# A change to a kernel

A Trainium2 kernel in raw Bass. Each change is traced through the code before it is run; then its result is given, and at the end why.

## The inputs

From the reference program:

~~~python
kernel_name = 'mk_pixart_seq_d2_seqx_r4_7b0447'
~~~

The reference program's inputs, by name, type and shape:

~~~text
x: float32 [8, 112, 256]
ctx_1024: float32 [8, 375, 256]
cond_1024: float32 [8, 256]
L0_xcond_Wq: float32 [256, 256]
L0_xcond_bq: float32 [256]
L0_xcond_Wkv: float32 [256, 512]
L0_xcond_bkv: float32 [512]
L0_xcond_Wp: float32 [256, 256]
L0_xcond_bp: float32 [256]
L0_xcond_Wss_q: float32 [256, 512]
L0_xcond_bss_q: float32 [512]
L0_xcond_Wss_kv: float32 [256, 512]
L0_xcond_bss_kv: float32 [512]
L1_xcond_ada_w: float32 [256, 1536]
L1_xcond_ada_b: float32 [1536]
L1_xcond_qkv_w: float32 [256, 768]
L1_xcond_qkv_b: float32 [768]
L1_xcond_self_o_w: float32 [256, 256]
L1_xcond_self_o_b: float32 [256]
L1_xcond_norm2_g: float32 [256]
L1_xcond_norm2_b: float32 [256]
L1_xcond_q_w: float32 [256, 256]
L1_xcond_q_b: float32 [256]
L1_xcond_kv_w: float32 [256, 512]
L1_xcond_kv_b: float32 [512]
L1_xcond_cross_o_w: float32 [256, 256]
L1_xcond_cross_o_b: float32 [256]
L1_xcond_mlp_w1: float32 [256, 1024]
L1_xcond_mlp_b1: float32 [1024]
L1_xcond_mlp_w2: float32 [1024, 256]
L1_xcond_mlp_b2: float32 [256]
~~~

## The kernel

This version passes the check below. Parts that the changes do not touch are left out, as marked.

~~~python
from contextlib import ExitStack
import numpy as np
import concourse.bass as bass
from concourse import mybir
F32 = mybir.dt.float32
BF16 = mybir.dt.bfloat16
ALU = mybir.AluOpType
ACT = mybir.ActivationFunctionType
AX_X = mybir.AxisListType.X
P = 128
B, T, L, C = 8, 112, 375, 256
H, D = 16, 16
CH = C // P
# ... lines 14 to 17 left out
KT = L // NT
# ... lines 19 to 21 left out
TERMS_K = [0, 1, 0, 1, 2, 0]
TERMS_Q = [0, 0, 1, 1, 0, 2]
NTERM = 6
DEEP = NTERM * D
AUG = DEEP + 3
QP = H * 2 * T + P - T
KW = H * L + 4
KRING = 3
# ... lines 30 to 32 left out
SEQ = ([(0, b) for b in range(6)] + [(1, 0), (1, 1), (0, 6), (1, 2), (1, 3), (0, 7)]
# ... lines 34 to 40 left out
def cross(i):
    return layer(i) != 1
def steps(i):
    return 12 if cross(i) else 4
def place(h):
    return h % HC * CH + h // HC
UNIT0 = [sum(steps(j) for j in range(i)) for i in range(NA + 1)]
CROSS = [i for i in range(NA) if cross(i)]
# ... lines 49 to 55 stand in the diff
def cross_start(ci):
    return START[CROSS[ci]] if ci >= 0 else {-1: 4, -2: 1, -3: 0}[ci]
LOAD = [0.0] * (END + 40)
TASKS = {}
def put(g, *task, cost=0.0):
    TASKS.setdefault(g, []).append(task)
    LOAD[g] += cost
    return g
def lightest(lo, hi, cost, *task):
    g = min(range(lo, hi + 1), key=lambda g: (LOAD[g] + 0.02 * (g - lo), g))
# ... lines 66 to 72 stand in the diff
    if cross(i):
        VALUES_AT[i] = [[START[i] + 4, START[i] + 7, START[i] + 10, end + 1][u // 3] for u in range(12)]
# ... lines 75 to 120 stand in the diff
        g = NORM_AT[lay, b] = TAIL_AT[i][2] + 1
        if lay < 3 and b % 2 == 0:
            g = NORM_AT[lay, b] = max(g, TAIL_AT[POS[lay - 1, b + 1]][2] - 2)
        if lay == 3 and b >= 6:
            X_AT[lay, b] = END
# ... lines 126 to 143 stand in the diff
for g in sorted(FILLS):
    for f in FILLS[g]:
        FILL_NO[f] = len(FILL_NO)
# ... lines 147 to 167 left out
SP_AT, SP_LOAD, SP_WANTS, ISSUED = {}, [0] * (END + 40), [], {}
def put_sp(g, *what, n=2):
    SP_AT.setdefault(g, []).append(what)
    SP_LOAD[g] += n
def spread_sp(g, *what):
    for part in range(3):
        while g >= PRE and SP_LOAD[g] >= 2:
            g += 1
        put_sp(g, *what, part)
    ISSUED[what] = g
# ... lines 178 to 184 stand in the diff
for g, key in sorted(SP_WANTS, key=lambda w: (w[0], len(w[1]))):
    spread_sp(g, "K" if len(key) == 1 else "J", key)
for g in SP_AT:
# ... lines 188 to 190 left out
    for g, cost in ((CHAIN_AT[i], 0.9), (N_AT[i], 0.2), (TAIL_AT[i][0], 0.7), (TAIL_AT[i][2], 0.45)):
# ... lines 192 to 195 left out
for ci in range(NC):
    for g in K_AT[ci]:
        BUSY[g] += 0.6
    if 2 <= ci < B:
        for g in STATS_AT[ci]:
            BUSY[g] += 0.45
        BUSY[XNC_AT[ci]] += 1.0
# ... lines 203 to 209 stand in the diff
        continue
# ... lines 211 to 221 stand in the diff
                                                       + 0.3 * max(0, chosen.count(g) - 1) + 0.2 * (g == last) + 0.005 * (g - first)))
        chosen.append(g)
        LOAD[g] += pe
        BUSY[g] += cost
    MAX_AT[i] = sorted(chosen)
MAXES, MAX_NO = invert(MAX_AT, True), {}
# ... lines 228 to 231 left out
MODS = [1.0, 0.0, 1.0, 0.0, 0.0, 1.0, 0.0, 1.0]
# ... lines 233 to 236 left out
def wait(eng, sem, count):
    if count > 0:
        eng.wait_ge(sem, count)
class Shared:
    pass
class Semaphores:
    def __init__(self, nc):
        self.nc, self.all = nc, []
    def new(self, name):
        self.all.append(self.nc.alloc_semaphore(name))
# ... lines 247 to 249 left out
    def __exit__(self, *_):
        self.nc.clear_and_free_semaphores(self.all)
        self.nc.all_engine_barrier()
def chunks(w):
    return w.rearrange("(k p) n -> p k n", p=P)
def allocate(nc, ctx):
    sh = Shared()
    def sb(name, shape, dt=F32):
        return ctx.enter_context(nc.sbuf_tensor(name, shape, dt))
    bank = [ctx.enter_context(nc.psum_tensor(f"bank{i}", [P, 512], F32)) for i in range(8)]
    sh.score, sh.score_t, sh.pv, sh.cx, sh.tb = bank[0:2], bank[2:4], bank[4], bank[5:7], bank[7]
    sh.ident, sh.ident_bf = sb("ident", [P, P]), sb("ident_bf", [P, P], BF16)
    sh.x = sb("x_tokens", [T, B, C])
    sh.ctx = [sb(f"ctx_tokens{r}", [KT, NT, C]) for r in range(2)]
    sh.ctx_stats, sh.ctx_mv, sh.ctx_rstd = (sb("ctx_stats", [KT, 2, NT, 6]), sb("ctx_mv", [KT, 2, NT, 2]), sb("ctx_rstd", [KT, 2, NT]))
    sh.ct = [sb(f"ctx_t{i}", [P, CH, L]) for i in range(2)]
    sh.wq = [sb("wq0", [P, CH, C]), sb("wqkv1", [P, CH, 3 * C])]
    sh.wq.append(sh.wq[0])
    sh.wkv = [sb("wkv0", [P, CH, 2 * C]), None, sb("wkv2", [P, CH, 2 * C])]
    sh.wo = [sb(f"wo{i}", [P, CH, C]) for i in range(3)]
    z = sb("late_space", [P, CH * 2 * HID + CH * B * T])
    sh.wss = z[:, 0:CH * 4 * C].rearrange("p (g k n) -> p g k n", g=2, k=CH)
    sh.wada = z[:, CH * 4 * C:CH * 10 * C].rearrange("p (k n) -> p k n", k=CH)
    sh.w1 = z[:, 0:CH * HID].rearrange("p (k n) -> p k n", k=CH)
    sh.w2 = z[:, CH * HID:2 * CH * HID].rearrange("p (k n) -> p k n", n=C)
    sh.xtm = z[:, 2 * CH * HID:].rearrange("p (k n) -> p k n", k=CH)
    q_space, k_space = sb("q_stack", [P, B // 2, QP], BF16), sb("k_self_stack", [P, 2, QP], BF16)
    sh.q_all, sh.k_self = q_space[0:AUG], k_space[0:AUG]
    q_words = q_space[:, :, :].rearrange("p b n -> p (b n)").bitcast(F32)
    k_words = k_space[:, :, :].rearrange("p b n -> p (b n)").bitcast(F32)
    sh.hid = [q_words[:, i * QP // 2:i * QP // 2 + NH * 2 * T].rearrange("p (m n) -> p m n", m=NH) for i in range(2)]
    sh.stage = [k_words[:, i * CH * C:(i + 1) * CH * C].rearrange("p (k n) -> p k n", k=CH) for i in range(4)]
    sh.stage += [z[:, i * CH * C:(i + 1) * CH * C].rearrange("p (k n) -> p k n", k=CH) for i in range(2)]
    sh.gate_m = k_words[0:T, 0:B * C].rearrange("t (b c) -> t b c", b=B)
    sh.yg = k_words[0:T, B * C:B * C + 2 * C].rearrange("t (b c) -> t b c", b=2)
    sh.gate_s = sb("gate_self", [T, 4, C])
    sh.bgate, sh.gates = sh.gate_s[0:B, 0:2, :], sh.gate_s[0:B, 2:4, :]
    sh.k_st = [sb(f"k_stack{i}", [AUG, KW], BF16) for i in range(KRING)]
    sh.kp = [sb(f"k_parts{i}", [P, 3, CH, L], BF16) for i in range(2)]
    sh.kr = sb("k_rest", [P, CH, L])
    sh.v_sb = [sb(f"v_tokens{i}", [P, NT, H, D + 1]) for i in range(2)]
    sh.v_self = sb("v_self", [T, 4, H, D + 1])
    sh.prob = [sb(f"prob{i}", [P, GH * T]) for i in range(NPROB)]
    sh.mod = sb("mod", [P, 8, CH, B])
    sh.bmod = sb("bmod", [P, 8, CH])
    sh.qkb = sb("bias_heads", [P, 6, CH])
    sh.g2, sh.b2 = sb("norm2_g", [P, CH]), sb("norm2_b", [P, CH])
    sh.bhid = sb("bias_hidden", [P, NH])
    sh.bv = sb("bias_values", [P, 3, CH])
    sh.bvw = sb("bias_values_wide", [P, CH, T])
    sh.bo = sb("bias_rows", [T, 4, C])
    sh.silu_t = sb("silu_t", [P, CH, B])
    sh.exp_t, sh.den_t = (sb(n, [P, CH, B]) for n in ("exp_t", "den_t"))
    sh.cond_t = sh.tb[:, 0:CH * B].rearrange("p (k b) -> p k b", k=CH)
    sh.st, sh.mv, sh.rstd = sb("x_stats", [T, 2, 6]), sb("x_mv", [T, 2, 2]), sb("x_rstd", [T, 2])
    sh.half, sh.veps, sh.ctx_veps = sb("half", [P, NT]), sb("x_veps", [T, 1]), sb("ctx_veps", [KT, NT])
    sh.pause = sb("pause", [T, 1])
    sh.xn = [sb(f"x_norm{i}", [T, C]) for i in range(3)]
    sh.xt = [sb(f"x_t{i}", [P, CH, 2 * T]) for i in range(2)]
    sh.full = sb("job_full", [P, CH, 2 * T])
    sh.rest = sb("job_rest", [P, CH, 2 * T])
    sh.part = [sb(f"job_part{i}", [P, 3, CH, 2 * T], BF16) for i in range(2)]
    sh.nmax = [sb(f"nmax{i}", [T, H]) for i in range(NMAX)]
    sh.nrest, sh.nparts = sb("nrest", [T, H]), sb("nparts", [T, 3, H], BF16)
    sh.nm_t = [sb(f"nm_t{i}", [3 * H, T], BF16) for i in range(2)]
    sh.pv_sb = sb("pv_sb", [P, NG * T])
    sh.rden, sh.on, sh.ot = sb("rden", [T, H]), sb("on", [T, C]), sb("ot", [P, CH, T])
    sh.bog = sb("bog", [T, C])
    sh.gated, sh.cond = z[0:T, CH * 2 * HID + CH * B * T - C:], z[0:B, CH * 2 * HID + CH * B * T - 2 * C:CH * 2 * HID + CH * B * T - C]
    return sh
def signals(sems):
    sg = Shared()
    sg.cond_in = sems.new("cond_in")
    sg.cond_psum = sems.new("cond_psum")
    sg.bmod_in = sems.new("bmod_in")
    sg.qkb0_in = sems.new("qkb0_in")
    sg.k_first_in = sems.new("k_first_in")
    sg.job_second_in = sems.new("job_second_in")
    sg.small_in = sems.new("small_in")
    sg.x_in0 = sems.new("x_in0")
    sg.x_in1 = sems.new("x_in1")
    sg.wss_kv_in = sems.new("wss_kv_in")
    sg.wss_q_in = sems.new("wss_q_in")
    sg.wada_in = sems.new("wada_in")
    sg.wlate_in = sems.new("wlate_in")
    sg.ada_in = sems.new("ada_in")
    sg.mlp_in = sems.new("mlp_in")
    sg.brow_in = sems.new("brow_in")
    sg.gate_dram = sems.new("gate_dram")
    sg.gate_m_in = sems.new("gate_m_in")
    sg.zeroed = sems.new("zeroed")
    sg.ident_set = sems.new("ident_set")
    sg.pads_set = sems.new("pads_set")
    sg.ones_set = sems.new("ones_set")
    sg.kself_set = sems.new("kself_set")
    sg.pv_zero = sems.new("pv_zero")
    sg.exp0 = sems.new("exp0")
    sg.silu_step = sems.new("silu_step")
    sg.silu_psum = sems.new("silu_psum")
    sg.silu_t_done = sems.new("silu_t_done")
    sg.mod_kv_psum = sems.new("mod_kv_psum")
    sg.mod_q_psum = sems.new("mod_q_psum")
    sg.mod_kv = sems.new("mod_kv")
    sg.mod_q = sems.new("mod_q")
    sg.mod_ada = sems.new("mod_ada")
    sg.bvw_done = sems.new("bvw_done")
    sg.bo_done = sems.new("bo_done")
    sg.gates_done = sems.new("gates_done")
# ... lines 358 to 399 left out
    sg.stage_in = [sems.new(f"stage_in{i}") for i in range(6)]
    sg.q0_ordered, sg.k0_ordered, sg.late_ordered = sems.new("q0_ordered"), sems.new("k0_ordered"), sems.new("late_ordered")
# ... lines 402 to 404 left out
def wait_filled(eng, sg, fill):
    eng.wait_ge(sg.fill_psum, FILL_NO[fill] + 1)
def wait_read(eng, sg, fill):
    n = FILL_NO[fill]
    eng.wait_ge(sg.fill_free[n % 2], n // 2 + 1)
# ... lines 410 to 413 left out
def by_dimension(w, c, at):
    return w[:, c, at:at + C].rearrange("p (m d h) -> p m d h", m=CH, h=HC)
# ... lines 416 to 419 left out
def by_head(w, c):
    return w[:, c, :].rearrange("p (m h d) -> p m d h", m=CH, d=D)
def tensor_program(pe, sh, sg):
# ... lines 423 to 429 left out
    def modulation(g, weights_in, psum):
        pe.wait_ge(weights_in, 16)
        for m in range(2):
            for k in range(CH):
                o = (m * CH + k) * B
                for kk in range(CH):
                    last = pe.matmul(sh.score[g][:, o:o + B], sh.wss[:, g, kk, m * C + k * P:m * C + (k + 1) * P],
                                     sh.silu_t[:, kk, :], start=kk == 0, stop=kk == CH - 1)
        last.then_inc(psum, 1)
    def scores_t(i, u):
        n, b = UNIT0[i] + u, batch(i)
        g, t = (u // NT, u % NT) if cross(i) else (u, 0)
# ... lines 442 to 448 stand in the diff
        for j in range(GH):
            h = g * GH + j
            o = at_place(place(h), b)
            at = place(h) * L + t * KT
            keys = sh.k_st[CIDX[i] % KRING][:, at:at + P] if cross(i) else sh.k_self[:, b // 2 % 2, o:o + P]
            last = pe.matmul(sh.score_t[n % 2][:, j * T:(j + 1) * T], keys, sh.q_all[:, b // 2, o:o + T], start=True, stop=True)
        last.then_inc(sg.st_psum, 1)
    def scores(i, k):
        n, b = MAX_NO[i, k], batch(i)
        if k == 0:
            if i == 0:
                pe.wait_ge(sg.pads_set, KRING + 1)
                pe.wait_ge(sg.mod_q, 4)
            j = JOB_NO["Q", pair_of(SEQ[i]), 0]
            pe.wait_ge(sg.job_in[j % 2], 16 * NTERM * (j // 2 + 1))
            if i == 1:
                pe.wait_ge(sg.job_second_in, 16 * NTERM)
            if not cross(i):
                j = JOB_NO["KS", pair_of(SEQ[i]), 0]
                pe.wait_ge(sg.job_in[j % 2], 16 * NTERM * (j // 2 + 1))
            if i == 0:
                pe.wait_ge(sg.k_first_in, 16 * NTERM)
            elif cross(i):
                pe.wait_ge(sg.k_in[CIDX[i] % KRING], 16 * NTERM * (CIDX[i] // KRING + 1))
        if i == 0 and k == HC:
            pe.wait_ge(sg.k_in[0], 16 * NTERM)
# ... lines 475 to 486 left out
    def values(i, u):
        n, b = UNIT0[i] + u, batch(i)
        g, t = (u // NT, u % NT) if cross(i) else (u, 0)
        rows = KT if cross(i) else T
        if u == 0:
# ... lines 492 to 498 stand in the diff
            else:
                wait_read(pe, sg, ("VS", SEQ[i], 0))
        pe.wait_ge(sg.exp_done, n + 1)
        for j in range(GH):
            h = g * GH + j
            v = sh.v_sb[CIDX[i] % 2][0:rows, t, h, :] if cross(i) else sh.v_self[:, b % 4, h, :]
            last = pe.matmul(sh.pv[32 * j:32 * j + D + 1, g * T:(g + 1) * T], v, sh.prob[n % NPROB][0:rows, j * T:(j + 1) * T],
                             start=t == 0, stop=t == (NT - 1 if cross(i) else 0))
        last.then_inc(sg.pv_psum, 1)
# ... lines 508 to 526 left out
    def fill(f):
        kind, i, n = f
        no, cx = FILL_NO[f], bank_of(sh, f)
# ... lines 530 to 538 left out
        elif kind == "K":
            w = sh.wkv[0 if i < B else 2]
            if n == 0:
                wait_read(pe, sg, ("T", i, 0))
                wait_read(pe, sg, ("T", i, 1))
                if i == 0:
                    pe.wait_ge(sg.k0_ordered, CH)
# ... lines 546 to 559 left out
        elif kind in ("Q", "KS"):
            lay, b = i
            wait_read(pe, sg, ("X", i, 0))
            wait_read(pe, sg, ("X", (lay, b + 1), 0))
# ... lines 564 to 574 left out
        elif kind == "VS":
            wait_read(pe, sg, ("X", i, 0))
            if i == (1, 0):
                pe.wait_ge(sg.wv_in[1], 16)
            for c in range(CH):
                last = pe.matmul(cx[0:T, 0:C], sh.xt[PAIR_NO[pair_of(i)] % 2][:, c, i[1] % 2 * T:(i[1] % 2 + 1) * T], sh.wq[1][:, c, 2 * C:3 * C], start=c == 0, stop=c == CH - 1)
        elif kind == "N":
            pe.wait_ge(sg.nm_step, 4 * (i + 1))
            if i == 0:
                pe.wait_ge(sg.ident_set, 2)
# ... lines 585 to 593 stand in the diff
                            last = pe.matmul(cx[:, o:o + B], sh.wada[:, kk, ADA_PART[m] + k * P:ADA_PART[m] + (k + 1) * P],
                                             sh.silu_t[:, kk, :], start=kk == 0, stop=kk == CH - 1)
            else:
# ... lines 597 to 614 left out
    def second_matmuls(p):
        for j in range(2):
# ... lines 617 to 620 left out
                last = pe.matmul((sh.pv, sh.tb)[j][0:T, 0:C], sh.hid[p % 2][:, m, j * T:(j + 1) * T], sh.w2[:, m, :],
                                 start=m == 0, stop=m == NH - 1)
# ... lines 623 to 631 stand in the diff
            fill(f)
        for i, k in MAXES.get(g, [])[:1]:
            scores(i, k)
        for i, k in TAILS.get(g, []):
# ... lines 636 to 647 left out
    for b in range(2):
        wait_read(pe, sg, ("X", (3, b), 0))
# ... lines 650 to 656 left out
    for b in range(2, 4):
        wait_read(pe, sg, ("X", (3, b), 0))
# ... lines 659 to 661 left out
    for b in range(4, 6):
        wait_read(pe, sg, ("X", (3, b), 0))
    first_matmuls(2, 0, 8)
    second_matmuls(1)
    for b in range(6, 8):
        wait_read(pe, sg, ("X", (3, b), 0))
# ... lines 668 to 670 left out
def x_modulation(sh, p, c):
    lay, b = p
# ... lines 673 to 676 left out
def scalar_program(act, sh, sg, ins):
    def exponential(i, u):
        n = UNIT0[i] + u
        rows = KT if cross(i) else T
# ... lines 681 to 690 left out
    def read(f):
        kind, i, n = f
        cx, free = bank_of(sh, f), free_of(sg, f)
# ... lines 694 to 720 left out
        elif kind == "X" and (0, 1) < i < (3, 6):
            wait_filled(act, sg, f)
            lay, b = i
# ... lines 724 to 746 left out
        elif kind == "VS":
# ... lines 748 to 750 left out
            act.activation(sh.v_self[:, i[1] % 4, :, 0:D], cx[0:T, 0:C].rearrange("p (h d) -> p h d", d=D), ACT.Copy).then_inc(free, 1)
# ... lines 752 to 759 left out
    def load_weight(i, what):
        if what == "wo":
            act.dma_start(sh.wo[i][:, :, :], chunks(ins[("L0_xcond_Wp", "L1_xcond_self_o_w", "L1_xcond_cross_o_w")[i]])).then_inc(sg.wo_in[i], 16)
        elif what == "stage":
# ... lines 764 to 766 left out
            act.dma_start(sh.stage[i], chunks(ins[name])[:, :, at:at + C]).then_inc(sg.stage_in[i], 16)
        elif what == "wv":
            if i == 1:
                act.dma_start(sh.wq[1][:, :, 2 * C:], chunks(ins["L1_xcond_qkv_w"])[:, :, 2 * C:]).then_inc(sg.wv_in[i], 16)
            else:
                act.dma_start(sh.wkv[2][:, :, C:], chunks(ins["L1_xcond_kv_w"])[:, :, C:]).then_inc(sg.wv_in[i], 16)
# ... lines 773 to 777 left out
            else:
                act.dma_start(sh.w2, ins["L1_xcond_mlp_w2"].rearrange("(k p) n -> p k n", p=P)).then_inc(sg.mlp_in, 16)
# ... lines 780 to 791 stand in the diff
    for n in range(2):
        load_head_bias(act, sh, sg, ins, n)
    act.wait_ge(sg.stage_in[0], 16)
    for c in range(CH):
        act.activation(by_dimension(sh.wq[0], c, 0), by_head(sh.stage[0], c), ACT.Copy).then_inc(sg.q0_ordered, 1)
    for g in range(END):
        if g in STEP_OF:
            i, u = STEP_OF[g]
            exponential(i, u)
            if i > 0 and u == 2:
# ... lines 802 to 816 stand in the diff
        if g in context_at:
            load_context(context_at[g])
# ... lines 819 to 824 left out
def first_small_loads(act, sh, sg, ins):
    act.dma_start(sh.cond[:, :], ins["cond_1024"]).then_inc(sg.cond_in, 16)
    with sh.nc.allow_non_contiguous_dma(reason="the biases of the modulation, a few KB"):
        act.dma_start(sh.bmod[:, 2:4, :], ins["L0_xcond_bss_kv"].rearrange("(m k p) -> p m k", k=CH, p=P)).then_inc(sg.bmod_in, 16)
        act.dma_start(sh.bmod[:, 0:2, :], ins["L0_xcond_bss_q"].rearrange("(m k p) -> p m k", k=CH, p=P)).then_inc(sg.bmod_in, 16)
def load_head_bias(act, sh, sg, ins, n):
    v, at = [(ins["L0_xcond_bq"], 0), (ins["L0_xcond_bkv"], 0), (ins["L1_xcond_qkv_b"], 0),
             (ins["L1_xcond_qkv_b"], C), (ins["L1_xcond_q_b"], 0), (ins["L1_xcond_kv_b"], 0)][n]
    rows = v[at:at + C].rearrange("(k h d) -> k d h", k=CH, d=D)
    with sh.nc.allow_non_contiguous_dma(reason="biases, a few KB in all"):
        for k in range(CH):
            act.dma_start(sh.qkb[:, n, k:k + 1], rows[k]).then_inc(sg.qkb0_in if n < 2 else sg.small_in, 16)
def load_norm2(act, sh, sg, ins):
# ... lines 838 to 850 stand in the diff
        for g, at in enumerate(ADA_GATE):
            sp.dma_start(sh.bgate[:, g, :], ins["L1_xcond_ada_b"][at:at + C].partition_broadcast(B)).then_inc(sg.ada_in, 16)
def vector_program(dve, sh, sg):
    def silu():
        dve.wait_ge(sg.exp0, 1)
        dve.tensor_scalar(sh.den_t[:, :, :], sh.exp_t[:, :, :], 1.0, None, ALU.add).then_inc(sg.silu_step, 1)
# ... lines 857 to 860 left out
    def modulation(m0, bank, psum, done):
        dve.wait_ge(sg.bmod_in, 16 * 2)
        dve.wait_ge(psum, 1)
        for m in range(2):
            for k in range(CH):
                o = (m * CH + k) * B
                dve.tensor_scalar(sh.mod[:, m0 + m, k, :], bank[:, o:o + B], sh.bmod[:, m0 + m, k:k + 1], MODS[m0 + m],
                                  ALU.add, ALU.add).then_inc(done, 1)
# ... lines 869 to 886 left out
    def norm_context(ci):
        dve.wait_ge(sg.cst_rstd, ci + 1)
        for t in range(NT):
            dve.tensor_scalar(sh.ctx[ci % 2][:, t, :], sh.ctx[ci % 2][:, t, :], sh.ctx_mv[:, ci % 2, t, 0:1], sh.ctx_rstd[:, ci % 2, t:t + 1],
                              ALU.subtract, ALU.mult).then_inc(sg.xnc_done, 1)
    def norm_stats(p):
        lay, b = p
        n = NORM_NO[p]
        if lay == 0:
            dve.wait_ge(sg.x_in0 if b < 2 else sg.x_in1, 16)
        else:
            dve.wait_ge(sg.x_done, POS[lay - 1, b] + 1)
        dve.bn_stats(sh.st[:, n % 2, :], sh.x[:, b, :]).then_inc(sg.xn_stats, 1)
        dve.wait_ge(sg.xn_stats, n + 1)
        wait(dve, sg.xn_done, n - 1)
        dve.bn_aggr(sh.mv[:, n % 2, :], sh.st[:, n % 2, :]).then_inc(sg.xn_aggr, 1)
    def norm(p):
        lay, b = p
# ... lines 905 to 918 left out
    def chain(i):
        nmax = sh.nmax[i % NMAX]
        dve.wait_ge(sg.max_done, max(MAX_NO[i, k] for k in range(H if cross(i) else 4)) + 1)
# ... lines 922 to 930 left out
    def tail(i, step):
        if step == 0:
# ... lines 933 to 936 left out
            dve.tensor_tensor(sh.on[:, :].rearrange("t (h d) -> t h d", d=D), tp[:, :, 0:D],
                              sh.rden[:, :].rearrange("t (h o) -> t h o", o=1).broadcast_to([T, H, D]), ALU.mult).then_inc(sg.on_done, 1)
        elif step == 2:
# ... lines 940 to 942 left out
            if cross(i):
                dve.tensor_tensor(xb, sh.tb[0:T, 0:C], xb, ALU.add).then_inc(sg.x_done, 1)
            else:
                dve.tensor_tensor(sh.gated[:, :], sh.tb[0:T, 0:C], sh.gate_s[:, batch(i) % 4, :], ALU.mult).then_inc(sg.gated_done, 1)
                dve.wait_ge(sg.gated_done, SELF_NO[i] + 1)
                dve.tensor_tensor(xb, sh.gated[:, :], xb, ALU.add).then_inc(sg.x_done, 1)
    def read_n(i):
# ... lines 950 to 952 left out
        dve.tensor_copy(sh.nm_t[i % 2][:, :], bank_of(sh, f)[0:3 * H, 0:T // 2].bitcast(BF16)).then_inc(free_of(sg, f), 1)
    def read(f):
        kind, i, n = f
        cx, free = bank_of(sh, f), free_of(sg, f)
        if kind == "K":
            dve.wait_ge(sg.kp0_done, CH * i + n + 1)
            wait(dve, sg.split[n], i)
            dve.scalar_tensor_tensor(sh.kr[:, n, :], cx[:, 0:L], sh.qkb[:, 2 * (0 if i < B else 2) + 1, n:n + 1], sh.kp[i % 2][:, 0, n, :],
# ... lines 961 to 977 stand in the diff
                    dve.tensor_tensor(sh.gates[:, g, :], cx[0:B, g * C:(g + 1) * C], sh.bgate[:, g, :], ALU.add).then_inc(sg.gates_done, 1)
                dve.wait_ge(sg.gates_done, 2)
                dve.memset(sh.pause[:, :], 0.0).then_inc(free, 1)
        elif kind == "B":
            wait_filled(dve, sg, f)
            dve.tensor_tensor(sh.bo[:, i, :], cx[0:T, 0:C], sh.bo[:, i, :], ALU.add).then_inc(free, 1)
# ... lines 984 to 991 left out
    def finish(p):
        for j in range(2):
# ... lines 994 to 999 left out
            dve.tensor_tensor(sh.x[:, b, :], sh.yg[:, j, :], sh.x[:, b, :], ALU.add).then_inc(sg.y_step, 1)
    def split_first_job():
        f = JOBS[0]
        part = sh.part[0]
        wait_read(dve, sg, f)
        dve.tensor_copy(part[:, 0, :, :], sh.full[:, :, :]).then_inc(sg.job_step, 1)
        dve.wait_ge(sg.job_step, 1)
        dve.tensor_tensor(sh.rest[:, :, :], sh.full[:, :, :], part[:, 0, :, :], ALU.subtract).then_inc(sg.job_step, 1)
        dve.wait_ge(sg.job_step, 2)
        dve.tensor_copy(part[:, 1, :, :], sh.rest[:, :, :]).then_inc(sg.job_step, 1)
        dve.wait_ge(sg.job_step, 3)
# ... lines 1011 to 1034 stand in the diff
                read_n(f[1])
        for i in CHAINS.get(g, []):
            chain(i)
        for i, k in MAXES.get(g, [])[:1]:
            maximum(i, k)
        for f in FILLS.get(g, []):
# ... lines 1041 to 1048 stand in the diff
        for p in NORMS.get(g - 3, []):
            if NORM_NO[p] >= 2:
                norm(p)
        for i, k in MAXES.get(g, [])[1:]:
# ... lines 1053 to 1072 left out
def gpsimd_program(pool, sh, sg):
# ... lines 1074 to 1081 left out
    def pads():
        for s in range(KRING):
            pool.memset(sh.k_st[s][0:DEEP, H * L:], 0.0).then_inc(sg.pads_set, 1)
        pool.memset(sh.q_all[0:DEEP, :, 2 * H * T:], 0.0).then_inc(sg.pads_set, 1)
# ... lines 1086 to 1097 stand in the diff
    def self_constants():
        pool.wait_ge(sg.late_ordered, 2 * CH)
        pool.wait_ge(sg.bvw_done, 2)
        pool.memset(sh.k_self[DEEP:AUG].rearrange("p b n -> p (b n)").bitcast(F32), BF_ONES).then_inc(sg.kself_set, 1)
        pool.wait_ge(sg.kself_set, 1)
        pool.memset(sh.k_self[0:DEEP, :, 2 * H * T:], 0.0).then_inc(sg.kself_set, 1)
    def wide_bias(i):
        if i == 0:
            pool.wait_ge(sg.brow_in, 16 * 7)
        else:
            wait_filled(pool, sg, ("B", i - 1, 0))
        pool.tensor_copy(sh.bvw[:, :, :], sh.bv[:, i, :].rearrange("p (c o) -> p c o", o=1).broadcast_to([P, CH, T])).then_inc(sg.bvw_done, 1)
    def order(i):
        pool.wait_ge(sg.stage_in[i], 16)
        if i == 4:
            wait_filled(pool, sg, ("Q", (0, 6), 0))
        w, at = ((sh.wq[1], 0), (sh.wq[1], C), (sh.wq[2], 0), (sh.wkv[2], 0))[i - 2]
        for c in range(CH):
            pool.tensor_copy(by_dimension(w, c, at), by_head(sh.stage[i], c)).then_inc(sg.late_ordered, 1)
    def context_rstd(ci):
        pool.wait_ge(sg.cst_aggr, NT * (ci + 1))
        wait(pool, sg.cst_rstd, ci)
        pool.tensor_scalar(sh.ctx_veps[:, :], sh.ctx_mv[:, ci % 2, :, 1], 1e-5, None, ALU.add).then_inc(sg.cst_veps, 1)
        pool.wait_ge(sg.cst_veps, ci + 1)
        pool.tensor_tensor(sh.ctx_rstd[:, ci % 2, :], sh.ctx_veps[:, :], sh.half[0:KT, 0:NT], ALU.pow).then_inc(sg.cst_rstd, 1)
    def rstd(p):
        n = NORM_NO[p]
        pool.wait_ge(sg.xn_aggr, n + 1)
        wait(pool, sg.xn_rstd, n)
        pool.tensor_scalar(sh.veps[:, :], sh.mv[:, n % 2, 1:2], 1e-5 if p[0] == 0 else 1e-6, None, ALU.add).then_inc(sg.xn_veps, 1)
        pool.wait_ge(sg.xn_veps, n + 1)
        pool.tensor_tensor(sh.rstd[:, n % 2:n % 2 + 1], sh.veps[:, :], sh.half[0:T, 0:1], ALU.pow).then_inc(sg.xn_rstd, 1)
    def split_keys(ci, m):
        par = ci % 2
        wait_read(pool, sg, ("K", ci, m))
        pool.tensor_copy(sh.kp[par][:, 1, m, :], sh.kr[:, m, :]).then_inc(sg.mid_done, 1)
        pool.wait_ge(sg.mid_done, CH * ci + m + 1)
        pool.tensor_tensor(sh.kp[par][:, 2, m, :], sh.kr[:, m, :], sh.kp[par][:, 1, m, :], ALU.subtract).then_inc(sg.split[m], 1)
    def split_job(f):
        j = JOB_NO[f]
        full, part = sh.full, sh.part[j % 2]
        wait_read(pool, sg, f)
        wait(pool, sg.job_in[j % 2], 16 * NTERM * (j // 2))
        if j == 2:
            pool.wait_ge(sg.job_second_in, 16 * NTERM)
        pool.tensor_copy(part[:, 0, :, :], full[:, :, :]).then_inc(sg.job_step, 1)
        pool.wait_ge(sg.job_step, 4 * j + 1)
        pool.tensor_tensor(sh.rest[:, :, :], full[:, :, :], part[:, 0, :, :], ALU.subtract).then_inc(sg.job_step, 1)
        pool.wait_ge(sg.job_step, 4 * j + 2)
        pool.tensor_copy(part[:, 1, :, :], sh.rest[:, :, :]).then_inc(sg.job_step, 1)
        pool.wait_ge(sg.job_step, 4 * j + 3)
        pool.tensor_tensor(part[:, 2, :, :], sh.rest[:, :, :], part[:, 1, :, :], ALU.subtract).then_inc(sg.job_step, 1)
    def gated_base(b, gate, bo, done, bogs):
        pool.tensor_tensor(sh.bog[:, :], gate, bo, ALU.mult).then_inc(sg.bog_done, 1)
        pool.wait_ge(sg.bog_done, bogs)
        pool.tensor_tensor(sh.x[:, b, :], sh.x[:, b, :], sh.bog[:, :], ALU.add).then_inc(done, 1)
    def base(i):
        lay, b = SEQ[i]
        pool.wait_ge(sg.xn_done, NORM_NO[SEQ[i]] + 1)
        if b == 0:
            wait_read(pool, sg, ("B", lay, 0))
        if cross(i):
            pool.tensor_tensor(sh.x[:, b, :], sh.x[:, b, :], sh.bo[:, lay, :], ALU.add).then_inc(sg.base_done, 1)
# ... lines 1161 to 1168 left out
            pool.wait_ge(sg.base_m_done, b)
        gated_base(b, sh.gate_m[:, b, :], sh.bo[:, 3, :], sg.base_m_done, B + b + 1)
    constants()
# ... lines 1172 to 1189 stand in the diff
        for f in FILLS.get(g, []):
            if f[0] == "K":
                split_keys(f[1], f[2])
            elif f[0] in ("Q", "KS") and f != JOBS[0]:
# ... lines 1194 to 1216 left out
    rstd((3, 7))
    mlp_base(7)
def stack_first_job(eng, sh, b, landed):
# ... lines 1220 to 1225 stand in the diff
        dest, terms = sh.q_all[:, f[1][1] // 2, 0:H * 2 * T], TERMS_Q
    else:
        dest, terms = sh.k_self[:, f[1][1] // 2 % 2, 0:H * 2 * T], TERMS_K
    for t in (2 * part, 2 * part + 1):
        eng.dma_start(dest[t:DEEP:NTERM, :].rearrange("d (h x) -> d h x", h=HC), sh.part[j % 2][:, terms[t], :, :]).then_inc(sg.job_in[j % 2], 16)
def sync_program(sp, sh, sg, ins, out, gate_rows):
    def load_keys(ci, part):
        if part == 0:
            if ci >= KRING:
                sp.wait_ge(sg.st_psum, UNIT0[CROSS[ci - KRING] + 1])
            for m in range(CH):
                sp.wait_ge(sg.split[m], ci + 1)
# ... lines 1238 to 1248 stand in the diff
                lay, b = f[1]
                sp.wait_ge(sg.st_psum, max(UNIT0[POS[lay - 1, b] + 1], UNIT0[POS[lay - 1, b + 1] + 1]))
            if f[0] == "KS" and f[1][1] >= 4:
                sp.wait_ge(sg.st_psum, max(UNIT0[POS[1, f[1][1] - 4] + 1], UNIT0[POS[1, f[1][1] - 3] + 1]))
            sp.wait_ge(sg.job_step, 4 * (JOB_NO[f] + 1))
        stack_job(sp, sh, sg, f, part)
    def load_maxima(i):
        wait_read(sp, sg, ("N", i, 0))
        b = batch(i)
        rows = sh.q_all[DEEP:AUG, b // 2, 0:H * 2 * T].rearrange("a (h x) -> a h x", h=H)
        sp.dma_start(rows[:, :, b % 2 * T:(b % 2 + 1) * T], sh.nm_t[i % 2][:, :]).then_inc(sg.nm_in[i % 2], 16)
    def load_gate(g):
        if g >= 4:
            sp.wait_ge(sg.x_done, POS[1, g - 4] + 1)
        sp.dma_start(sh.gate_s[:, g % 4, :], gate_rows[g, 0, :].partition_broadcast(T)).then_inc(sg.gate_in[g % 4], 16)
    def load_ctx(i):
# ... lines 1265 to 1283 stand in the diff
                load_keys(*what[1], what[2])
            elif what[0] == "J":
# ... lines 1286 to 1291 stand in the diff
            sp.wait_ge(sg.gates_done, 2)
            sp.dma_start(gate_rows, sh.gates[:, :, :]).then_inc(sg.gate_dram, 16)
        if g == START[4] + 3:
# ... lines 1295 to 1331 left out
def kernel(**inputs):
# ... lines 1333 to 1338 left out
    for name, value in inputs.items():
        a = _np.ascontiguousarray(value)
        arrays[f"in_{name}_dram"] = a
        ins[name] = nc.dram_tensor(f"in_{name}_dram", a.shape, _mybir.dt.from_np(a.dtype), kind="ExternalInput").ap()
# ... lines 1343 to 1346 left out
~~~

## The check

Each version is built for the chip and then run in the instruction-level simulator with its race detector on. The run must end, and the outputs must be finite and agree with the reference within bounds. A version can fail by a data race, a semaphore race, a deadlock, NaN or inf, wrong values, a read of memory that it has not written, or a refusal by the build. The simulator fills memory that was never written with NaN and refuses most reads of bytes that still belong to an earlier tile. The race detector takes semaphore waits and drains, with what follows from them, as order. Queue order serves between TensorE's matmuls and transposes, except in the row-tile case below; on another engine it does not order a compute instruction's write after an earlier compute instruction's read, whatever the distance. It also counts as data races, when nothing orders them, two engines on one PSUM bank and 32-partition quadrant, reads included; two matmuls from different row tiles of one tiling mode into one bank and quadrant; and two Pool instructions in which different Q7 cores both read or both write the same 16 partitions, the cores being counted from each operand's start partition. A wait on an engine's compute instruction covers its earlier compute instructions. Most reads of SBUF or PSUM bytes last written under another tensor's name are refused, padding included.

## Change 1, to the kernel above

~~~diff
--- before.py
+++ after.py
@@ -49,7 +49,7 @@
 NC = len(CROSS)
 CIDX = {i: n for n, i in enumerate(CROSS)}
 SELF_NO = {i: n for n, i in enumerate(j for j in range(NA) if not cross(j))}
-PRE = 17
+PRE = 16
 START = [PRE + n for n in UNIT0]
 END = START[NA]
 STEP_OF = {START[i] + u: (i, u) for i in range(NA) for u in range(steps(i))}
@@ -66,7 +66,7 @@
     return put(g, *task, cost=cost)
 for i in range(NA):
     for u in range(steps(i)):
-        LOAD[START[i] + u] += 0.3
+        LOAD[START[i] + u] += 0.2
 MAX_AT, CHAIN_AT, N_AT, VALUES_AT, TAIL_AT, K_LAND = {}, {}, {}, {}, {}, {}
 for i in range(NA):
     end = START[i + 1]
@@ -75,46 +75,49 @@
     else:
         VALUES_AT[i] = [[START[i] + 3, end + 1][u // 2] for u in range(4)]
     for g in sorted(set(VALUES_AT[i])):
-        LOAD[g] += 0.65 if cross(i) else 0.45
+        LOAD[g] += 0.7 if cross(i) else 0.5
     nxt = steps(i + 1) if i + 1 < NA else 12
     TAIL_AT[i] = [end + 3, end + 5, end + (8 if nxt == 12 else 6)]
-    for g, cost in zip(TAIL_AT[i], (0.44, 0.2, 0.86)):
+    for g, cost in zip(TAIL_AT[i], (0.4, 0.2, 0.8)):
         LOAD[g] += cost
 for i in range(NA):
-    CHAIN_AT[i], N_AT[i] = (13, 14) if i == 0 else (START[i] - 5, START[i] - 4)
+    lead = 4 if cross(i) and cross(i - 1) else 5 if cross(i - 1) else 7
+    CHAIN_AT[i], N_AT[i] = (12, 13) if i == 0 else (START[i] - lead - 1, START[i] - lead)
 for i in range(NA):
     put(N_AT[i], "N", i, 0, cost=0.1)
 T_AT, K_AT, V_AT, STATS_AT, XNC_AT = {}, {}, {}, {}, {}
-T_AT[0], K_AT[0], V_AT[0] = [0, 0], [2, 2], [3, 3, 4]
-T_AT[1], K_AT[1] = [4, 5], [6, 7]
+T_AT[0], K_AT[0], V_AT[0] = [1, 1], [2, 2], [6, 7, 8]
+T_AT[1], K_AT[1] = [3, 3], [4, 5]
+T_AT[2], K_AT[2] = [START[0], START[0] + 1], [START[0] + 2, START[0] + 4]
+COST = {"T": 0.24, "K": 1.05, "V": 0.8}
 for kind, at in (("T", T_AT), ("K", K_AT), ("V", V_AT)):
     for ci, where in list(at.items()):
         for n, g in enumerate(where):
-            put(g, kind, ci, n, cost={"T": 0.33, "K": 1.1, "V": 0.86}[kind])
-for ci in range(2, NC):
+            put(g, kind, ci, n, cost=COST[kind])
+for ci in range(3, NC):
     g = cross_start(ci - 2)
-    T_AT[ci] = [put(g - 6, "T", ci, 0, cost=0.33), put(g - 5, "T", ci, 1, cost=0.33)]
-for ci in range(2, NC):
+    T_AT[ci] = [put(g - 6, "T", ci, 0, cost=0.24), put(g - 5, "T", ci, 1, cost=0.24)]
+for ci in range(3, NC):
     g = cross_start(ci - 2)
-    K_AT[ci] = [put(g - 3, "K", ci, 0, cost=1.1), put(g - 1, "K", ci, 1, cost=1.1)]
+    K_AT[ci] = [put(g - 3, "K", ci, 0, cost=1.05), put(g - 1, "K", ci, 1, cost=1.05)]
 for ci in range(1, NC):
     g = cross_start(ci - 1)
-    v0 = put(g + 2, "V", ci, 0, cost=0.86)
-    V_AT[ci] = [v0, put(g + 3, "V", ci, 1, cost=0.86), put(g + 5, "V", ci, 2, cost=0.86)]
+    v0 = put(g + (2 if ci > 1 else 3), "V", ci, 0, cost=0.8)
+    V_AT[ci] = [v0, put(g + (3 if ci > 1 else 5), "V", ci, 1, cost=0.8), put(g + (5 if ci > 1 else 6), "V", ci, 2, cost=0.8)]
 for ci in range(B):
-    STATS_AT[ci] = [T_AT[ci][0] - 6 + t for t in range(3)] if ci >= 2 else [0, 0, 0]
+    STATS_AT[ci] = [5, 5, 5] if ci == 2 else [T_AT[ci][0] - 6 + t for t in range(3)] if ci > 2 else [0, 0, 0]
     XNC_AT[ci] = T_AT[ci][0] - 3 if ci >= 2 else 0
 NORM_AT, X_AT, Q_AT, KS_AT, VS_AT = {}, {}, {}, {}, {}
-for b, (n, x) in enumerate([(0, 1), (0, 1), (3, 8), (4, 9)]):
-    NORM_AT[0, b], X_AT[0, b] = n, put(x, "X", (0, b), 0, cost=0.22)
-Q_AT[0, 0] = put(1, "Q", (0, 0), 0, cost=1.5)
-Q_AT[0, 2] = put(11, "Q", (0, 2), 0, cost=1.5)
+for b, (n, x) in enumerate([(0, 0), (0, 0), (2, 9), (3, 10)]):
+    NORM_AT[0, b], X_AT[0, b] = n, put(x, "X", (0, b), 0, cost=0.2)
+Q_AT[0, 0] = put(0, "Q", (0, 0), 0, cost=1.4)
+Q_AT[0, 2] = put(14, "Q", (0, 2), 0, cost=1.4)
 for b in range(4, 8):
     g = START[(b - 4) // 2] + 3 * (b % 2) - 2
     NORM_AT[0, b] = g
-    X_AT[0, b] = lightest(g + 5, g + 6, 0.22, "X", (0, b), 0)
+    X_AT[0, b] = lightest(g + 5, g + 6, 0.2, "X", (0, b), 0)
     if b % 2:
-        Q_AT[0, b - 1] = lightest(X_AT[0, b] + 2, X_AT[0, b] + 5, 1.5, "Q", (0, b - 1), 0)
+        Q_AT[0, b - 1] = lightest(X_AT[0, b] + 2, X_AT[0, b] + 5, 1.4, "Q", (0, b - 1), 0)
 for lay in (1, 2, 3):
     for b in sorted(range(B), key=lambda b: POS[lay - 1, b]):
         i = POS[lay - 1, b]
@@ -126,18 +129,19 @@
             put(END, "X", (lay, b), 0)
             NORM_AT[lay, b] = min(g, END) if b == 6 else END
             continue
-        X_AT[lay, b] = lightest(g + 5, g + 6, 0.22, "X", (lay, b), 0)
+        X_AT[lay, b] = lightest(g + 5, g + 6, 0.2, "X", (lay, b), 0)
         if lay < 3 and b % 2:
             x = max(X_AT[lay, b], X_AT[lay, b - 1])
-            q = Q_AT[lay, b - 1] = lightest(x + 2, x + 3, 1.5, "Q", (lay, b - 1), 0)
+            q = Q_AT[lay, b - 1] = lightest(x + 2, x + 3, 1.4, "Q", (lay, b - 1), 0)
             if lay == 1:
-                ks = KS_AT[lay, b - 1] = lightest(q + 2, q + 4, 1.5, "KS", (lay, b - 1), 0)
+                ks = KS_AT[lay, b - 1] = lightest(q + 2, q + 4, 1.4, "KS", (lay, b - 1), 0)
                 for bb in (b - 1, b):
-                    VS_AT[lay, bb] = lightest(x + 2, ks + 2, 0.43, "VS", (lay, bb), 0)
-B_AT = [15, START[2] + 3, START[4] + 8]
+                    VS_AT[lay, bb] = lightest(x + 2, ks + 2, 0.75, "VS", (lay, bb), 0)
+B_AT = [START[0] + 7, START[2] + 3, START[4] + 8]
 for n, g in enumerate(B_AT):
-    put(g, "B", n, 0, cost=0.43)
-A_AT = [lightest(START[0] + 6, START[0] + 11, 2.0, "A", 0, 0), lightest(START[1] + 1, START[1] + 10, 1.2, "A", 1, 0)]
+    put(g, "B", n, 0, cost=0.8)
+A_AT = [lightest(START[0] + 6, START[0] + 9, 2.6, "A", 0, 0), lightest(START[0] + 10, START[1] + 2, 2.6, "A", 1, 0),
+        lightest(START[1] + 3, START[1] + 10, 1.3, "A", 2, 0)]
 FILL_RANK = {k: n for n, k in enumerate(("N", "K", "X", "Q", "KS", "VS", "V", "T", "B", "A"))}
 FILLS = {g: sorted(t, key=lambda f: FILL_RANK[f[0]]) for g, t in TASKS.items()}
 FILL_NO = {}
@@ -178,7 +182,7 @@
 for i in range(NA):
     put_sp(N_AT[i], "N", i, 0, n=1)
 for part in range(3):
-    put_sp(8, "K", (1,), part)
+    put_sp(5, "K", (1,), part)
 for g, key in [(K_AT[ci][1] + 3, (ci,)) for ci in range(2, NC)] + \
         [({"Q": Q_AT, "KS": KS_AT}[f[0]][f[1]] + (3 if f != JOBS[1] else 4), f) for f in JOBS[1:]]:
     SP_WANTS.append((g, key))
@@ -203,7 +207,7 @@
 for i in range(NA):
     last = CHAIN_AT[i] - 1
     if i == 0:
-        MAX_AT[i] = [8 + k // 3 for k in range(H - 1)] + [12]
+        MAX_AT[i] = [6 + k // 3 for k in range(12)] + [10, 10, 11, 11]
         for g in MAX_AT[i]:
             LOAD[g] += 0.18
             BUSY[g] += 0.55
@@ -211,11 +215,11 @@
     lay, b = SEQ[i]
     ready = max(ISSUED.get(("J", (kind, (lay, b - b % 2), 0)), 4) for kind in ("Q", "KS")) + 3
     ci = CIDX.get(i)
-    first = max(ISSUED.get(("K", (ci,)), 12) + 3, ready, last - 18) if cross(i) else max(ready, last - 10)
+    first = max(ISSUED.get(("K", (ci,)), 9) + 3, ready, last - 18) if cross(i) else max(ready, last - 10)
     if i >= NMAX:
         first = max(first, CHAIN_AT[i - NMAX] + 1)
     count = H if cross(i) else 4
-    cost, pe = (0.55, 0.18) if cross(i) else (0.65, 0.3)
+    cost, pe = (0.55, 0.16) if cross(i) else (0.65, 0.25)
     chosen = []
     for k in range(count):
         g = min(range(first, last + 1), key=lambda g: (max(LOAD[g] + pe, BUSY[g] + cost) - max(LOAD[g], BUSY[g])
@@ -442,7 +446,9 @@
         if u == 0:
             pe.wait_ge(sg.nm_in[i % 2], 16 * (i // 2 + 1))
             if i == 0:
-                pe.wait_ge(sg.ones_set, 1)
+                pe.wait_ge(sg.ones_set, 2)
+            if i == 2:
+                pe.wait_ge(sg.ones_set, KRING + 3)
             if i == POS[1, 0]:
                 pe.wait_ge(sg.kself_set, 2)
         wait(pe, sg.exp_done, n - 1)
@@ -492,7 +498,7 @@
             wait(pe, sg.pv_read, i)
             if i == 0:
                 pe.wait_ge(sg.pv_zero, 1)
-                pe.wait_ge(sg.ones_set, KRING + 3)
+                pe.wait_ge(sg.ones_set, 5)
             if cross(i):
                 for m in range(NT):
                     wait_read(pe, sg, ("V", CIDX[i], m))
@@ -585,9 +591,9 @@
             last = pe.transpose(cx[0:3 * H, 0:T // 2].bitcast(BF16), sh.nparts[:, :, :].rearrange("t a h -> t (a h)"),
                                 sh.ident_bf[0:T, 0:T])
         elif kind == "A":
-            if i == 0:
+            if i < 2:
                 pe.wait_ge(sg.wada_in, 16)
-                for m in range(4):
+                for m in (2 * i, 2 * i + 1):
                     for k in range(CH):
                         o = (m * CH + k) * B
                         for kk in range(CH):
@@ -623,9 +629,8 @@
             last.then_inc(sg.y_psum, 1)
     condition()
     modulation(1, sg.wss_kv_in, sg.mod_kv_psum)
+    modulation(0, sg.wss_q_in, sg.mod_q_psum)
     for g in range(END):
-        if g == 1:
-            modulation(0, sg.wss_q_in, sg.mod_q_psum)
         if g in STEP_OF:
             scores_t(*STEP_OF[g])
         for f in FILLS.get(g, []):
@@ -780,12 +785,12 @@
     def load_context(ci):
         wait_filled(act, sg, ("T", ci - 2, 1))
         act.dma_start(sh.ctx[ci % 2][:, :, :], ins["ctx_1024"][ci % B].rearrange("(p t) c -> p t c", t=NT)).then_inc(sg.ctx_in[ci % 2], 16)
-    weights_at = {5: (0, "wo"), 9: (2, "stage"), 12: (3, "stage"), START[0] + 3: (1, "wv"), START[0] + 9: (1, "wo"),
+    weights_at = {7: (0, "wo"), 13: (2, "stage"), 15: (3, "stage"), START[0] + 3: (1, "wv"), START[0] + 9: (1, "wo"),
                   START[2] + 5: (4, "stage"), START[2] + 10: (5, "stage"), START[3] + 3: (2, "wv"), START[3] + 8: (2, "wo"),
                   START[6] + 1: (0, "mlp"), START[7] + 4: (1, "mlp")}
     context_at = {}
     for ci in range(2, NC):
-        context_at[T_AT[ci - 2][1] + 1 if ci > 2 else 3] = ci
+        context_at[T_AT[ci - 2][1] + 1 if ci > 2 else 2] = ci
     first_small_loads(act, sh, sg, ins)
     act.wait_ge(sg.cond_psum, 1)
     act.activation(sh.exp_t[:, :, :], sh.cond_t, ACT.Exp, scale=-1.0).then_inc(sg.exp0, 1)
@@ -802,15 +807,14 @@
                 read_pv(i - 1)
         for f in FILLS.get(g, []):
             read(f)
-            if f == ("K", 0, 0):
-                act.wait_ge(sg.job_step, 4)
-                stack_first_job(act, sh, 0, sg.job_in[0])
         for i, k in TAILS.get(g, []):
             if k == 1:
                 read_ot(i)
-        if 6 <= g < 10:
-            load_head_bias(act, sh, sg, ins, g - 4)
-        if g == 10:
+        if g == 3:
+            stack_first_keys(act, sh, sg, 0)
+        if 8 <= g < 12:
+            load_head_bias(act, sh, sg, ins, g - 6)
+        if g == 12:
             load_norm2(act, sh, sg, ins)
         if g in weights_at:
             load_weight(*weights_at[g])
@@ -838,13 +842,16 @@
     with sh.nc.allow_non_contiguous_dma(reason="scale and bias of a norm"):
         act.dma_start(sh.g2[:, :], ins["L1_xcond_norm2_g"].rearrange("(k p) -> p k", p=P)).then_inc(sg.small_in, 16)
         act.dma_start(sh.b2[:, :], ins["L1_xcond_norm2_b"].rearrange("(k p) -> p k", p=P)).then_inc(sg.small_in, 16)
-def late_small_loads(sp, sh, sg, ins):
+def load_bias_rows(sp, sh, sg, ins):
     nc = sh.nc
     with nc.allow_non_contiguous_dma(reason="biases, a few KB in all"):
         for n, (v, at) in enumerate([(ins["L0_xcond_bkv"], C), (ins["L1_xcond_qkv_b"], 2 * C), (ins["L1_xcond_kv_b"], C)]):
             sp.dma_start(sh.bv[:, n, :], v[at:at + C].rearrange("(k p) -> p k", p=P)).then_inc(sg.brow_in, 16)
         for n, v in enumerate([ins["L0_xcond_bp"], ins["L1_xcond_self_o_b"], ins["L1_xcond_cross_o_b"], ins["L1_xcond_mlp_b2"]]):
             sp.dma_start(sh.bo[:, n, :], v.partition_broadcast(T)).then_inc(sg.brow_in, 16)
+def load_ada_biases(sp, sh, sg, ins):
+    nc = sh.nc
+    with nc.allow_non_contiguous_dma(reason="biases, a few KB in all"):
         sp.dma_start(sh.bhid[:, :], ins["L1_xcond_mlp_b1"].rearrange("(k p) -> p k", p=P)).then_inc(sg.ada_in, 16)
         for m, at in enumerate(ADA_PART):
             sp.dma_start(sh.bmod[:, 4 + m, :], ins["L1_xcond_ada_b"][at:at + C].rearrange("(k p) -> p k", p=P)).then_inc(sg.ada_in, 16)
@@ -961,17 +968,14 @@
                                      ALU.add, ALU.subtract).then_inc(free, 1)
         elif kind == "A":
             wait_filled(dve, sg, f)
-            if i == 0:
+            if i < 2:
                 dve.wait_ge(sg.ada_in, 16 * 7)
-                for m in range(4):
+                for m in (2 * i, 2 * i + 1):
                     for k in range(CH):
                         o = (m * CH + k) * B
-                        last = dve.tensor_scalar(sh.mod[:, 4 + m, k, :], cx[:, o:o + B], sh.bmod[:, 4 + m, k:k + 1], MODS[4 + m],
-                                                 ALU.add, ALU.add)
-                        if (m, k) != (3, CH - 1):
-                            last.then_inc(sg.mod_ada, 1)
-                last.then_inc(sg.mod_ada, 1)
-                dve.wait_ge(sg.mod_ada, 8)
+                        dve.tensor_scalar(sh.mod[:, 4 + m, k, :], cx[:, o:o + B], sh.bmod[:, 4 + m, k:k + 1], MODS[4 + m],
+                                          ALU.add, ALU.add).then_inc(sg.mod_ada, 1)
+                dve.wait_ge(sg.mod_ada, 4 * i + 4)
                 dve.memset(sh.pause[:, :], 0.0).then_inc(free, 1)
             else:
                 for g in range(2):
@@ -1011,24 +1015,25 @@
         dve.tensor_tensor(part[:, 2, :, :], sh.rest[:, :, :], part[:, 1, :, :], ALU.subtract).then_inc(sg.job_step, 1)
     dve.memset(sh.pv[:, :], 0.0).then_inc(sg.pv_zero, 1)
     silu()
+    for p in ((0, 0), (0, 1)):
+        norm_stats(p)
+    modulation(2, sh.score[1], sg.mod_kv_psum, sg.mod_kv)
     for t in range(NT):
         context_stats(0, t)
     for p in ((0, 0), (0, 1)):
-        norm_stats(p)
-    norm_context(0)
-    modulation(2, sh.score[1], sg.mod_kv_psum, sg.mod_kv)
-    for p in ((0, 0), (0, 1)):
         norm(p)
-    dve.wait_ge(sg.stage_in[1], 16)
-    for c in range(CH):
-        dve.tensor_copy(by_dimension(sh.wkv[0], c, 0), by_head(sh.stage[1], c)).then_inc(sg.k0_ordered, 1)
     modulation(0, sh.score[0], sg.mod_q_psum, sg.mod_q)
     dve.wait_ge(sg.mod_q, 4)
     for p in ((0, 0), (0, 1)):
         read_first_x(p)
+    norm_context(0)
+    dve.wait_ge(sg.stage_in[1], 16)
+    for c in range(CH):
+        dve.tensor_copy(by_dimension(sh.wkv[0], c, 0), by_head(sh.stage[1], c)).then_inc(sg.k0_ordered, 1)
     for t in range(NT):
         context_stats(1, t)
     split_first_job()
+    norm_context(1)
     for g in range(END):
         for f in FILLS.get(g, []):
             if f[0] == "N":
@@ -1041,8 +1046,6 @@
             read(f)
         for i, k in TAILS.get(g, []):
             tail(i, k)
-        if g == 2:
-            norm_context(1)
         for p in NORMS.get(g, []):
             if NORM_NO[p] >= 2:
                 norm_stats(p)
@@ -1086,12 +1089,11 @@
     def ones(i):
         if i == 0:
             pool.wait_ge(sg.ident_set, 2)
-        elif i == 2:
-            pool.wait_ge(sg.split[1], 2)
-            pool.wait_ge(sg.cst_rstd, 3)
+        if i == 2:
+            pool.wait_ge(sg.xn_rstd, sum(g < START[0] for g in NORM_AT.values()))
         pool.memset(sh.k_st[i][DEEP:AUG].bitcast(F32), BF_ONES).then_inc(sg.ones_set, 1)
     def value_ones():
-        pool.wait_ge(sg.ones_set, KRING)
+        pool.wait_ge(sg.ones_set, 2)
         for s in range(2):
             pool.memset(sh.v_sb[s][:, :, :, D:D + 1], 1.0).then_inc(sg.ones_set, 1)
         pool.memset(sh.v_self[:, :, :, D:D + 1], 1.0).then_inc(sg.ones_set, 1)
@@ -1172,18 +1174,18 @@
     ones(0)
     ones(1)
     pool.wait_ge(sg.ones_set, 2)
-    context_rstd(0)
     for p in ((0, 0), (0, 1)):
         rstd(p)
+    context_rstd(0)
     pads()
+    context_rstd(1)
     for g in range(END):
-        if g == 2:
-            context_rstd(1)
-        if g == 8:
+        if g == 6:
+            value_ones()
+            wide_bias(0)
+        if g == START[0] + 1:
             ones(2)
-            value_ones()
-        if g == 10:
-            wide_bias(0)
+            pool.wait_ge(sg.ones_set, KRING + 3)
         for p in NORMS.get(g - 1, []):
             if NORM_NO[p] >= 2:
                 rstd(p)
@@ -1220,6 +1222,11 @@
     for t, term in enumerate(TERMS_Q):
         rows = sh.q_all[t:DEEP:NTERM, 0, 0:H * 2 * T].rearrange("d (x n) -> d x n", n=2 * T)
         eng.dma_start(rows[:, :, b * T:(b + 1) * T], sh.part[0][:, term, :, b * T:(b + 1) * T]).then_inc(landed, 16)
+def stack_first_keys(eng, sh, sg, m):
+    eng.wait_ge(sg.split[m], 1)
+    for t, term in enumerate(TERMS_K):
+        rows = sh.k_st[0][t:DEEP:NTERM, 0:H * L].rearrange("d (h x n) -> d h x n", x=CH, n=L)
+        eng.dma_start(rows[:, :, m, :], sh.kp[0][:, term, m, :]).then_inc(sg.k_first_in if m == 0 else sg.k_in[0], 16)
 def stack_job(eng, sh, sg, f, part):
     j = JOB_NO[f]
     if f[0] == "Q":
@@ -1238,11 +1245,6 @@
         for t in (2 * part, 2 * part + 1):
             sp.dma_start(sh.k_st[ci % KRING][t:DEEP:NTERM, 0:H * L].rearrange("d (h x) -> d h x", h=HC),
                          sh.kp[ci % 2][:, TERMS_K[t], :, :]).then_inc(sg.k_in[ci % KRING], 16)
-    def load_first_keys(m):
-        sp.wait_ge(sg.split[m], 1)
-        for t, term in enumerate(TERMS_K):
-            rows = sh.k_st[0][t:DEEP:NTERM, 0:H * L].rearrange("d (h x n) -> d h x n", x=CH, n=L)
-            sp.dma_start(rows[:, :, m, :], sh.kp[0][:, term, m, :]).then_inc(sg.k_first_in if m == 0 else sg.k_in[0], 16)
     def load_job(f, part):
         if part == 0:
             if f[0] == "Q" and f[1][0] > 0:
@@ -1265,19 +1267,21 @@
         sp.dma_start(sh.ctx[i][:, :, :], ins["ctx_1024"][i].rearrange("(p t) c -> p t c", t=NT)).then_inc(sg.ctx_in[i], 16)
     x_in = ins["x"].rearrange("b n c -> n b c")
     sp.dma_start(sh.wss[:, 1, :, :], chunks(ins["L0_xcond_Wss_kv"])).then_inc(sg.wss_kv_in, 16)
+    sp.dma_start(sh.wss[:, 0, :, :], chunks(ins["L0_xcond_Wss_q"])).then_inc(sg.wss_q_in, 16)
+    sp.dma_start(sh.x[:, 0:2, :], x_in[:, 0:2, :]).then_inc(sg.x_in0, 16)
     load_ctx(0)
-    sp.dma_start(sh.x[:, 0:2, :], x_in[:, 0:2, :]).then_inc(sg.x_in0, 16)
-    sp.dma_start(sh.wss[:, 0, :, :], chunks(ins["L0_xcond_Wss_q"])).then_inc(sg.wss_q_in, 16)
+    sp.dma_start(sh.stage[0], chunks(ins["L0_xcond_Wq"])).then_inc(sg.stage_in[0], 16)
     sp.dma_start(sh.stage[1], chunks(ins["L0_xcond_Wkv"])[:, :, 0:C]).then_inc(sg.stage_in[1], 16)
-    sp.dma_start(sh.stage[0], chunks(ins["L0_xcond_Wq"])).then_inc(sg.stage_in[0], 16)
     sp.dma_start(sh.wkv[0][:, :, C:], chunks(ins["L0_xcond_Wkv"])[:, :, C:]).then_inc(sg.wv_in[0], 16)
     load_ctx(1)
     sp.dma_start(sh.x[:, 2:B, :], x_in[:, 2:B, :]).then_inc(sg.x_in1, 16)
-    late_small_loads(sp, sh, sg, ins)
+    load_bias_rows(sp, sh, sg, ins)
     for g in range(END):
+        if g == 0:
+            sp.wait_ge(sg.job_step, 4)
+            stack_first_job(sp, sh, 0, sg.job_in[0])
         if g == 2:
-            for m in range(CH):
-                load_first_keys(m)
+            stack_first_keys(sp, sh, sg, 1)
             stack_first_job(sp, sh, 1, sg.job_second_in)
         for what in SP_AT.get(g, []):
             if what[0] == "K":
@@ -1286,6 +1290,8 @@
                 load_job(what[1], what[2])
             else:
                 load_maxima(what[1])
+        if g == N_AT[0]:
+            load_ada_biases(sp, sh, sg, ins)
         if g == START[0]:
             sp.dma_start(sh.wada[:, :, :], chunks(ins["L1_xcond_ada_w"])).then_inc(sg.wada_in, 16)
         if g == START[2] + 3:
~~~

### Trace

**Step 1, inventory.**
- Schedule: `PRE` goes 17→16. `LOAD` costs change, and `CHAIN_AT`/`N_AT` get a variable `lead`. T, K, V, stats, X, Q, B and A slots move, and A becomes three fills.
- SP: keys 1 move 8→5. The maxima of i=0 and the default of `first` move.
- PE: `ones_set` waits become 2, 5 and `KRING + 3`. A covers i<2. `modulation(0)` moves ahead of the loop.
- ACT: weight, context and bias loads move. Job 0 stacking leaves ACT and the first keys, m=0, enter it.
- Bias loading splits into `load_bias_rows` and `load_ada_biases`.
- DVE: A splits, the prologue is reordered, and `norm_context(1)` moves forward.
- Pool: `ones(2)`, `value_ones`, `wide_bias(0)` and both `context_rstd` calls move.
- SP: input order changes, `stack_first_job` enters at g=0, and the helper `stack_first_keys` is added.

**Step 2, slots by hand.** START[0]=16, START[1]=28, START[2]=40. At g=0 the fills are X(0,0), X(0,1), Q(0,0), because rank puts X before Q, so they are numbers 0, 1, 2. T(0,*) are 3 and 4, and K(0,*) are 5 and 6. `wait_read` uses `fill_free[n % 2]` with `n // 2 + 1`, so numbering follows the new order by itself. X now precedes T. A wait for the identity in front of X would stand in `condition()`, which is left out.

**Step 3, does the prologue close a cycle?** DVE runs silu, `norm_stats` twice, `modulation(2)`, `context_stats(0)`, then `norm`. Pool runs `rstd` twice before `context_rstd(0)`, so `norm` gets `xn_rstd` without needing context data. PE runs both modulations, then X, which feeds from `xn_done`. DVE reads it in `read_first_x`. PE then runs Q, whose `wait_read` on both X is met. ACT has passed `stage_in[0]` and reads Q. DVE does `norm_context(0)` (`cst_rstd` 1), orders wkv0, does stats 1 and splits job 0. `norm_context(1)` needs `cst_rstd` 2, which Pool gives before its loop, after `pads()`. No arrow points back.

**Step 4, PSUM of the modulations.** `modulation(1)` writes `sh.score[1]` and `modulation(0)` writes `sh.score[0]`: different banks. DVE reads bank 1 after `mod_kv_psum` while PE may write bank 0. The first `scores` waits `mod_q` 4, which also covers the earlier DVE reads of `score[1]`.

**Step 5, first keys and job.** ACT at g=3 runs `eng.wait_ge(sg.split[m], 1)` for m=0. Pool's `split_keys(0, 0)` is at g=2, fed by the DVE read at g=2, fed by ACT's own g=2 read, so ACT is past what it waits on. SP at g=2 does m=1 into `k_in[0]`, again 6×16=96. `scores(0, 0)` waits `k_first_in` 96 and `scores(0, HC)` waits `k_in[0]` 96. Each half keeps its own semaphore. SP at g=0 waits `job_step` 4, the last step of the DVE split, then adds 96 to `job_in[0]`. ACT loses its `job_step` 4 wait. Whether its next write of `sh.full`, for Q(0,2) at g=14, has its own wait is in lines left out.

**Step 6, `ones_set`.** Pool increments: ones(0), ones(1) → 2; `value_ones` at g=6 → 5; `ones(2)` at g=17 → 6. `scores_t(0)` needs rows 96–98 of `k_st[0]`, and `k_st[1]` serves i=1; both are set at 2. `values(0)` needs the value ones, set at 5. i=2 is ci=2, which reads `k_st[2]`, and it waits 6. Counts agree. Columns `D:D+1` do not meet the V writes.

**Step 7, Q7 cores.** `ones(2)` writes partitions 96–98 counted from start 96, so core 0 writes them, whereas operands starting at 0 give those partitions to core 6. The Trainium skill says Pool program order is no barrier between cores. Are earlier Pool writes ordered? The wait is on `xn_rstd` = number of norms with g<16: slots 0, 0, 2, 3, 14, so 5. `rstd` for slot 14 is issued at iteration 15, after `split_job` of Q(0,2) at 14, the last printed Pool work. K(2) starts at 18 and stats of 3 at 16, so `context_rstd(3)` is later. The wait covers earlier instructions. Afterwards `pool.wait_ge(sg.ones_set, KRING + 3)` fences later ones. The value 5 is reached before iteration 17, so it cannot hang. The slots of `order` and `base` are not printed. At the start, `wait_ge(sg.ones_set, 2)` fences ones(0/1) from `rstd`.

**Step 8, context ring.** Load 2 at g=2 waits T(0,1), filled at g=1. Stats 2 run at 5, normalisation at 13, T(2) at 16 and 17. `ct[0]` is last read by V(0) at 8. Tight case: V(1) at 19, 21, 22 reads `ct[1]`, and T(3) at 22, 23 refills it. Rank puts V before T on PE; the reader's wait on T would imply the V matmuls are complete. Load 3 at g=4 follows T(1,1) at 3. `context_at` keys 2, 4, 18 do not collide.

**Step 9, norms.** (0,2) has n=2: stats at 2, `rstd` at 3, norm at 5, X at 9. (0,3) runs one slot later, X at 10, before Q(0,2) at 14. `wait(dve, sg.xn_done, n - 1)` for n=3 asks 2, met by the prologue; n=4 at slot 14 asks 3, met at slot 5.

**Step 10, maxima and chains.** Slots 6..9 three each plus 10, 10, 11, 11 give 16 entries = H; the chain is at 12, N at 13, scores at 16. With leads 4, 5, 7: N(6)=S6−5, N(7)=S6−3, N(8)=S6+1, still increasing. The i=1 chain is at 23; its maxima start at 12, after those of i=0.

**Step 11, biases and A.** `brow_in` gets 3+4=7 increments, matching `16 * 7` in `wide_bias(0)`. `ada_in` gets 1+4+2=7, matching the A read. A(0) computes m=0,1 and waits `mod_ada` 4; A(1) computes m=2,3 and waits 8; A(2) takes the gates branch. Offsets reach (3·2+1)·8+8=64 columns. `wada` is issued at START[0], before A(0), earliest 22.

**Step 12, B moves 15→23.** Could Pool stand before `wait_read(("B", 0, 0))` in `base(0)`, or in `wide_bias(1)`, ahead of `rstd` for the norm at 17? DVE would then stop by 20 and never read B. The slots of both calls are left out, so nothing printed shows this cycle.

**Step 13, weighing.** No printed line gives a fault. The riskiest new access is `ones(2)` amid Pool work, closed by the `xn_rstd` wait at 5 and the `KRING + 3` wait after it. Remaining risk lies in unprinted Pool slots and in consumers of A. The forecast is a pass.

Verdict before the run: it passes the check (chance of passing: 77 in 100).

### Result

The version passed the check. It also gave the right result on a Trainium2 chip.

## Why change 1 passed

A near version failed with a data race:

~~~text
RaceCondition: Serialization hazard (Pool instruction with Q7 core 6 writing SBUF partitions 96-111 then Pool instruction with Q7 core 0 writing SBUF partitions 96-111): the earlier instruction is Pool instruction #48 and engine Pool is only synchronized with Pool instructions through #47 when the current instruction issues; two Q7 cores both reading, or both writing, the same 16 SBUF partitions at the same time can corrupt data and hang the Pool engine (seen on trn2 hardware). Make the Pool engine wait for the earlier instruction's completion before it issues the current one.
Earlier instruction:
[cut]
~~~

From that version to this one (the hunks that bear on the fault; 2 others are left out):

~~~diff
--- before.py
+++ after.py
@@ -1090,4 +1090,6 @@
         if i == 0:
             pool.wait_ge(sg.ident_set, 2)
+        if i == 2:
+            pool.wait_ge(sg.xn_rstd, sum(g < START[0] for g in NORM_AT.values()))
         pool.memset(sh.k_st[i][DEEP:AUG].bitcast(F32), BF_ONES).then_inc(sg.ones_set, 1)
     def value_ones():
@@ -1184,4 +1186,5 @@
         if g == START[0] + 1:
             ones(2)
+            pool.wait_ge(sg.ones_set, KRING + 3)
         for p in NORMS.get(g - 1, []):
             if NORM_NO[p] >= 2:
~~~

The place most easily broken is the Pool memset in `ones(2)`. It writes `sh.k_st[i][DEEP:AUG]`, partitions 96 to 98. Counted from that start, core 0 writes them, while in an operand starting at partition 0 they belong to core 6.

The message gives this rule: two cores must not both write the same 16 partitions unordered. The Trainium skill also says that consecutive Pool instructions are no barrier between cores.

Just before, at iteration 15, `rstd` for the norm of slot 14 waits `xn_veps` and then issues the `ALU.pow` into `sh.rstd`. That operand has 112 rows from partition 0, so core 6 writes 96-111. Nothing printed waits for this pow before `ones(2)` at 17.

The near version had no such wait, and its message fits: synchronized through #47 (likely the `veps` add), not #48 (likely the pow). The part of the message printed here does not name the pair. This version adds `pool.wait_ge(sg.xn_rstd, sum(g < START[0] for g in NORM_AT.values()))`, which is 5 and is met by that pow.

`pool.wait_ge(sg.ones_set, KRING + 3)`, at 6, guards the other side, before later Pool work; that fence missing alone was not run.

The trace in hindsight. The forecast was right. Step 7 decided it: it found the start-96 core shift, counted the five norms at 0, 0, 2, 3 and 14, and placed `rstd` at iteration 15 before `ones(2)` at 17. It did not name the pow into `sh.rstd` as the exposed write, though its wait covers exactly that. Steps 2, 5, 7 and 12 left points to omitted lines: the identity wait, the next write of `sh.full`, the slots of `order` and `base`, and a possible cycle through B at 23. The pass shows no race or hang from them.

To carry over. When a Pool write starting at a nonzero partition such as 96 moves, go through the Pool instructions issued before it and after it, not only the nearest, and check that a completion wait or a drain separates it from each where the core maps overlap.
